# A change to a kernel

A Trainium2 kernel in Tile for eight cores. Each change is traced through the code before it is run; then its result is given, and at the end why.

## The inputs

From the reference program:

~~~python
kernel_name = 'mk_adaln_ffn_d2_seqx_r4_14c0d7'
~~~

The reference program's inputs, by name, type and shape, before any split over the cores:

~~~text
x: bfloat16 [8, 256, 256]
cond_8: bfloat16 [8, 8]
L0_cond_W_base: bfloat16 [256, 256]
L0_cond_b_base: bfloat16 [256]
L0_cond_As: bfloat16 [8, 16, 256]
L0_cond_Bs: bfloat16 [8, 256, 16]
L0_ffn_ln_g: bfloat16 [256]
L0_ffn_ln_b: bfloat16 [256]
L0_ffn_aw1: bfloat16 [256, 1024]
L0_ffn_ab1: bfloat16 [1024]
L0_ffn_aw2: bfloat16 [1024, 256]
L0_ffn_ab2: bfloat16 [256]
L0_ffn_gate_w: bfloat16 [256, 6]
L0_ffn_gate_b: bfloat16 [6]
L0_ffn_ew1: bfloat16 [6, 256, 512]
L0_ffn_eb1: bfloat16 [6, 512]
L0_ffn_ew2: bfloat16 [6, 512, 256]
L0_ffn_eb2: bfloat16 [6, 256]
L0_ffn_gens: bfloat16 [4, 256, 256]
L0_ffn_gc_w: bfloat16 [512, 1]
L0_ffn_gc_b: bfloat16 [1]
L1_cond_weight: bfloat16 [8, 256, 256]
L1_cond_mask: bfloat16 [256, 256]
L1_cond_bias: bfloat16 [256]
L1_ffn_router_w: bfloat16 [256, 14]
L1_ffn_rms_w: bfloat16 [14, 256]
L1_ffn_w1: bfloat16 [14, 256, 512]
L1_ffn_w2: bfloat16 [14, 512, 256]
L1_ffn_rms_w_s: bfloat16 [2, 256]
L1_ffn_w1_s: bfloat16 [2, 256, 512]
L1_ffn_w2_s: bfloat16 [2, 512, 256]
~~~

## The kernel

This version passes the check below. Parts that the changes do not touch are left out, as marked.

~~~python
import concourse.bass as bass
import concourse.tile as tile
from concourse import mybir
from concourse.masks import make_identity
from concourse.kernels.custom_comms.mesh import tile_mesh_allgather_device
F32 = mybir.dt.float32
BF = mybir.dt.bfloat16
AF = mybir.ActivationFunctionType
OP = mybir.AluOpType
GROUPS = [list(range(8))]
SQUARINGS = 5
def input_shard_spec():
    return {
        "x": (("core_a", "core_b", "hbm"), None, None),
        "cond_8": (("core_a", "core_b", "hbm"), None),
        "L0_ffn_gens": (("core_a", "core_b"), None, None),
    }
def kernel(tc, ins, outs):
    nc = tc.nc
    out = outs[0]
    ins = {k: v[:] for k, v in ins.items()}
    from contextlib import ExitStack
    with ExitStack() as ctx:
        cst = ctx.enter_context(tc.sbuf_pool(name="cst", bufs=1))
        wrk = ctx.enter_context(tc.sbuf_pool(name="wrk", bufs=2))
        psH = ctx.enter_context(tc.psum_pool(name="psH", bufs=5))
        psO = ctx.enter_context(tc.psum_pool(name="psO", bufs=3))
        psM = psO
        def ct(shape, dt, name):
            return cst.tile(shape, dt, name=name, tag=name)
        ident = ct([128, 128], BF, "ident")
# ... lines 32 to 37 stand in the diff
        g_sb = ct([128, 2, 256], BF, "g_sb")
        nc.sync.dma_start(out=g_sb[:], in_=ins["L0_ffn_gens"][0].rearrange("(c p) f -> p c f", p=128))
        x_sb = ct([128, 2, 256], BF, "x_sb")
        nc.scalar.dma_start(out=x_sb[:], in_=ins["x"][0].rearrange("(c p) f -> p c f", p=128))
        wb_sb = ct([128, 2, 256], BF, "wb_sb")
        nc.sync.dma_start(out=wb_sb[:], in_=ins["L0_cond_W_base"].rearrange("(c p) f -> p c f", p=128))
        as_sb = ct([128, 256], BF, "as_sb")
        nc.scalar.dma_start(out=as_sb[:], in_=ins["L0_cond_As"].rearrange("e r c -> (e r) c"))
        nc.scalar.activation(warm[:], warm[:], AF.Gelu)
        rowsA = ct([128, 128], BF, "rowsA")
        nc.vector.memset(rowsA[:], 0.0)
        rowb = ct([128, 1280], BF, "rowb")
        nc.vector.memset(rowb[:], 0.0)
        rowsB = ct([128, 128], BF, "rowsB")
        nc.vector.memset(rowsB[:], 0.0)
        eb2p = ct([128, 256], BF, "eb2p")
        nc.vector.memset(eb2p[:], 0.0)
        sel0 = ct([128, 128], BF, "sel0")
        nc.vector.memset(sel0[:], 0.0)
        nc.vector.memset(sel0[0:1, :], 1.0)
        bs_sb = ct([128, 2, 8, 16], BF, "bs_sb")
        nc.sync.dma_start(out=bs_sb[:, 0], in_=ins["L0_cond_Bs"][:, 0:128, :].rearrange("e o r -> o e r"))
        nc.scalar.dma_start(out=bs_sb[:, 1], in_=ins["L0_cond_Bs"][:, 128:256, :].rearrange("e o r -> o e r"))
        nc.sync.dma_start(out=rowb[0:1, 0:256], in_=ins["L0_cond_b_base"].unsqueeze(0))
        nc.sync.dma_start(out=rowsA[0:2, :], in_=r2(ins["L0_ffn_ln_g"]))
        nc.sync.dma_start(out=rowsA[2:4, :], in_=r2(ins["L0_ffn_ln_b"]))
        nc.sync.dma_start(out=rowsA[4:12, :], in_=r2(ins["L0_ffn_ab1"]))
        nc.sync.dma_start(out=rowsA[12:14, :], in_=r2(ins["L0_cond_b_base"]))
        gw = ct([128, 2, 6], BF, "gw")
        nc.gpsimd.dma_start(out=gw[:], in_=ins["L0_ffn_gate_w"].rearrange("(c p) e -> p c e", p=128))
        nc.gpsimd.dma_start(out=rowb[0:1, 1024:1030], in_=ins["L0_ffn_gate_b"].unsqueeze(0))
        nc.gpsimd.dma_start(out=rowsB[0:24, :], in_=ins["L0_ffn_eb1"].rearrange("e (c p) -> (e c) p", p=128))
        nc.gpsimd.dma_start(out=eb2p[0:6, :], in_=ins["L0_ffn_eb2"])
        nc.gpsimd.dma_start(out=rowb[0:1, 768:1024], in_=ins["L0_ffn_ab2"].unsqueeze(0))
        cb = ct([128, 8], BF, "cb")
        nc.gpsimd.dma_start(out=cb[:], in_=ins["cond_8"][0].partition_broadcast(128))
        aw1 = ct([128, 2, 1024], BF, "aw1")
        aw2 = ct([128, 8, 256], BF, "aw2")
        ew1 = [ct([128, 2, 512], BF, f"ew1_{e}") for e in range(6)]
        ew2 = [ct([128, 4, 256], BF, f"ew2_{e}") for e in range(6)]
        lw = ct([128, 8, 2, 256], BF, "lw")
        msk = ct([128, 2, 256], BF, "msk")
        w1 = [ct([128, 2, 512], BF, f"w1_{e}") for e in range(16)]
        w2 = [ct([128, 4, 256], BF, f"w2_{e}") for e in range(16)]
        big = []
        for c in range(2):
            big.append((aw1[:, c], ins["L0_ffn_aw1"][c * 128:(c + 1) * 128, :]))
        for c in range(2):
            big.append((aw2[:, 4 * c:4 * c + 4], ins["L0_ffn_aw2"][c * 512:(c + 1) * 512].rearrange("(c p) d -> p c d", p=128)))
        for e in range(6):
            big.append((ew1[e][:], ins["L0_ffn_ew1"][e].rearrange("(c p) h -> p c h", p=128)))
            big.append((ew2[e][:], ins["L0_ffn_ew2"][e].rearrange("(c p) d -> p c d", p=128)))
# ... lines 90 to 92 left out
        for e in range(16):
            s1 = ins["L1_ffn_w1_s"][e] if e < 2 else ins["L1_ffn_w1"][e - 2]
            s2 = ins["L1_ffn_w2_s"][e] if e < 2 else ins["L1_ffn_w2"][e - 2]
            big.append((w1[e][:], s1.rearrange("(c p) h -> p c h", p=128)))
            big.append((w2[e][:], s2.rearrange("(c p) d -> p c d", p=128)))
        DEPTH = 4
        hist = []
        for dst, src in big:
            i_ = nc.sync.dma_start(out=dst, in_=src)
            if len(hist) >= DEPTH:
                tc.add_manual_dep(i_.ins, hist[-DEPTH].ins.name, mybir.DependencyInfo(mybir.DependencyClass.Sync, mybir.DependencyReason.DATA), reason="pace")
            hist.append(i_)
        nc.gpsimd.dma_start(out=rowsB[24:52, :], in_=ins["L1_ffn_rms_w"].rearrange("e (c p) -> (e c) p", p=128))
        nc.gpsimd.dma_start(out=rowsB[52:56, :], in_=ins["L1_ffn_rms_w_s"].rearrange("e (c p) -> (e c) p", p=128))
        rowg = ct([128, 512], BF, "rowg")
        nc.vector.memset(rowg[:], 0.0)
        nc.gpsimd.dma_start(out=rowg[0:1, :], in_=ins["L0_ffn_gc_w"].rearrange("p o -> o p"))
        nc.gpsimd.dma_start(out=rowb[0:1, 256:512], in_=ins["L1_cond_bias"].unsqueeze(0))
        gcb = ct([128, 1], BF, "gcb")
        nc.gpsimd.dma_start(out=gcb[:], in_=ins["L0_ffn_gc_b"].partition_broadcast(128))
        rw = ct([128, 2, 14], BF, "rw")
        nc.gpsimd.dma_start(out=rw[:], in_=ins["L1_ffn_router_w"].rearrange("(c p) e -> p c e", p=128))
        def mm(o, l, r, s, e):
            nc.tensor.matmul(o, lhsT=l, rhs=r, start=s, stop=e)
        def tps(dst, src):
            nc.tensor.transpose(dst, src, ident[:])
        def copy_v(dst, src):
            nc.vector.tensor_copy(dst, src)
        def copy_s(dst, src):
            nc.scalar.copy(dst, src)
        def transpose256(src, name):
            ps = psM.tile([128, 2, 256], BF, name=name, tag="o")
            for c in range(2):
                for m in range(2):
                    tps(ps[:, c, m * 128:(m + 1) * 128], src[:, m, c * 128:(c + 1) * 128])
            return ps
        sc = 2.0 ** -SQUARINGS
        def ew(name, tag=None, bufs=1):
            return cst.tile([128, 2, 2, 256], BF, name=name, tag=tag or name, bufs=bufs)
        def sst(o, a, s, b):
# ... lines 133 to 185 stand in the diff
            nc.vector.tensor_copy(selL[:], E[:].rearrange("p k i (c f) -> p k (i c) f", f=128)[:, :, bass.ds((1 - vtr) * 2 + vch, 1), :].rearrange("p k a f -> p k (a f)"))
# ... lines 187 to 228 stand in the diff
            ts = slice(t * 128, (t + 1) * 128)
            py = psO.tile([128, 256], F32, name=f"py{t}", tag="o")
            for c in range(2):
# ... lines 232 to 237 stand in the diff
            nc.vector.bn_aggr(mv[:], bst[:])
# ... lines 239 to 248 stand in the diff
                tps(pz[:, c, :], z[:, c * 128:(c + 1) * 128])
# ... lines 250 to 255 stand in the diff
            nc.vector.tensor_copy(dst[..., 0:n], src_f32)
            nc.vector.tensor_tensor(out=dst[..., n:2 * n], in0=src_f32, in1=dst[..., 0:n], op=OP.subtract)
        def router_consts():
            ggf = ct([128, 2, 6], F32, "ggf")
            for c in range(2):
# ... lines 261 to 266 stand in the diff
            uf = ct([128, 6], F32, "uf")
            copy_v(uf[:], ps[:, 0:6])
            nc.vector.tensor_tensor(out=uf[:], in0=uf[:], in1=ps[:, 6:12], op=OP.add)
# ... lines 270 to 275 stand in the diff
                for c in range(2):
                    mm(ps[:, k, :], wb_sb[:, c, k * 128:(k + 1) * 128], gg[:, c, :], c == 0, False)
                mm(ps[:, k, :], as_sb[:, k * 128:(k + 1) * 128], uu[:], False, True)
# ... lines 279 to 289 stand in the diff
                    mm(ps[:, j, :], bb[:, c, j, :], gg[:, c, :], c == 0, c == 1)
            for c in range(2):
                mm(ps[:, 2, 0:6], bb[:, c, 2, :], gw[:, c, :], c == 0, False)
# ... lines 293 to 298 stand in the diff
            mv, rstd = S["mv"], S["rstd"]
            pl = psM.tile([128, 12], F32, name=f"pl{t}", tag="o")
            for c in range(2):
                mm(pl[:], xT[:, c, ts], vv[:, c, :], c == 0, c == 1)
            lg = ct([128, 8], F32, f"lg{t}")
            nc.vector.memset(lg[:, 6:8], -1e30)
            tmp = wrk.tile([128, 6], F32, name="ltmp", tag="ltmp")
            nc.vector.tensor_tensor(out=tmp[:], in0=pl[:, 0:6], in1=kk[:, 0, :], op=OP.add)
            nc.vector.tensor_tensor(out=tmp[:], in0=tmp[:], in1=pl[:, 6:12], op=OP.add)
            tm2 = wrk.tile([128, 6], F32, name="ltm2", tag="ltm2")
            nc.vector.tensor_scalar(out=tm2[:], in0=kk[:, 1, :], scalar1=mv[:, 0:1], scalar2=None, op0=OP.mult)
            nc.vector.tensor_tensor(out=tmp[:], in0=tmp[:], in1=tm2[:], op=OP.subtract)
            nc.vector.scalar_tensor_tensor(out=lg[:, 0:6], in0=tmp[:], scalar=rstd[:], in1=kk[:, 2, :], op0=OP.mult, op1=OP.add)
            m8 = wrk.tile([128, 8], F32, name="m8", tag="m8")
            nc.vector.max(m8[:], lg[:])
            d = wrk.tile([128, 1], F32, name="d", tag="d")
# ... lines 315 to 320 stand in the diff
            nc.vector.tensor_scalar(out=ge2[:], in0=lg[:, 0:6], scalar1=m8[:, 1:2], scalar2=w2_[:], op0=OP.is_ge, op1=OP.mult)
            ge1 = wrk.tile([128, 6], F32, name="ge1", tag="ge1")
            nc.vector.tensor_scalar(out=ge1[:], in0=lg[:, 0:6], scalar1=m8[:, 0:1], scalar2=th[:], op0=OP.is_ge, op1=OP.mult)
            wf = ct([128, 6], F32, f"wf{t}")
            nc.vector.tensor_tensor(out=wf[:], in0=ge1[:], in1=ge2[:], op=OP.add)
# ... lines 326 to 380 stand in the diff
            copy_v(cpb[:], ps[:, 0:56])
        cbf = ct([128, 8], F32, "cbf")
        gcbh = ct([128, 1], F32, "gcbh")
        gcB = ct([128, 2, 256], BF, "gcB")
        def gate_consts():
            nc.vector.tensor_scalar(out=gcbh[:], in0=gcb[:], scalar1=0.5, scalar2=None, op0=OP.mult)
            ps = psM.tile([128, 2, 256], F32, name="ps_gc", tag="o")
            mm(ps[:].rearrange("p a b -> p (a b)"), sel0[:], rowg[:], True, True)
            copy_s(gcB[:], ps[:])
        rr = ct([128, 2, 257], BF, "rr")
        def rotation():
            def pr(L, R, name):
                p_ = psH.tile([128, 2, 256], F32, name=name, tag="h")
                for m in range(2):
                    for k in range(2):
                        mm(p_[:, m, :], L(k)[:, m * 128:(m + 1) * 128], R(k), k == 0 and m == 0, k == 1 and m == 1)
                return p_
            r01T = ct([128, 2, 256], BF, "r01T")
            r23 = ct([128, 2, 256], BF, "r23")
            a_ = pr(lambda k: eall[:, 2 + k, :], lambda k: eall[:, k, :], "ps_r01")
# ... lines 401 to 406 stand in the diff
            junk = ct([128, 256], F32, "rgj")
# ... lines 408 to 413 stand in the diff
            junk = wrk.tile([128, 256], F32, name="laj", tag="laj")
            nc.vector.tensor_tensor_reduce(out=junk[:], in0=S["ab"][:], in1=gcB[:, 0, :], scale=0.5, scalar=gcbh[:], op0=OP.mult, op1=OP.add, accum_out=la[:])
            S["la"] = la
        def l0_tail(t):
            S = st[t]
            nb = S["nb"]
            pn = psM.tile([128, 2, 128], BF, name=f"pnT{t}", tag="o")
            for c in range(2):
# ... lines 422 to 427 stand in the diff
            th = wrk.tile([128, 1], F32, name="gth", tag="gth")
# ... lines 429 to 456 stand in the diff
            xh = st[t]["xh"]
            nc.vector.tensor_scalar(out=xs[:, 0, :], in0=xh[:, 0, :], scalar1=cpb[:, k:k + 1], scalar2=None, op0=OP.mult)
            nc.gpsimd.tensor_scalar(out=xs[:, 1, :], in0=xh[:, 1, :], scalar1=cpb[:, k + 1:k + 2], scalar2=None, op0=OP.mult)
            return xs
        def l1_head(t):
            S = st[t]
            py = psM.tile([128, 256], F32, name=f"py1{t}", tag="o")
            for c in range(2):
                mm(py[:], S["x1T"][:, c, :], wbt[:, c, :], c == 0, False)
            mm(py[:], sel0[:], rowb[:, 256:512], False, True)
# ... lines 467 to 477 stand in the diff
            xh = ct([128, 2, 128], BF, f"xh{t}")
# ... lines 479 to 484 stand in the diff
            pl = psM.tile([128, 14], F32, name=f"pl1{t}", tag="o")
            for c in range(2):
                mm(pl[:], xh[:, c, :], rw[:, c, :], c == 0, c == 1)
            sd = wrk.tile([128, 1], F32, name="sd", tag="sd")
            nc.vector.tensor_tensor(out=sd[:], in0=ms[:], in1=rs[:], op=OP.mult)
            lg = ct([128, 16], F32, f"lg1{t}")
            nc.vector.tensor_scalar(out=lg[:, 0:14], in0=pl[:], scalar1=sd[:], scalar2=None, op0=OP.mult)
# ... lines 492 to 501 stand in the diff
            num = wrk.tile([128, 15], F32, name="num", tag="num")
            nc.vector.tensor_scalar(out=num[:], in0=u[:], scalar1=-1.0, scalar2=1.0, op0=OP.mult, op1=OP.add)
            ex = wrk.tile([128, 15], F32, name="ex", tag="ex")
            nc.vector.tensor_tensor(out=ex[:], in0=num[:], in1=den[:], op=OP.mult)
            zs = wrk.tile([128, 1], F32, name="zs", tag="zs")
            nc.vector.reduce_sum(zs[:], ex[:, 0:14], axis=mybir.AxisListType.X)
            s1_ = wrk.tile([128, 1], F32, name="s1_", tag="s1_")
            nc.vector.scalar_tensor_tensor(out=s1_[:], in0=zs[:], scalar=1e-9, in1=ex[:, 14:15], op0=OP.mult, op1=OP.add)
            nc.vector.tensor_scalar(out=s1_[:], in0=s1_[:], scalar1=1.0, scalar2=None, op0=OP.add)
            nc.vector.reciprocal(s1_[:], s1_[:])
            mk = wrk.tile([128, 14], F32, name="mk", tag="mk")
            nc.vector.tensor_scalar(out=mk[:], in0=lg[:, 0:14], scalar1=m8[:, 1:2], scalar2=s1_[:], op0=OP.is_ge, op1=OP.mult)
# ... lines 514 to 567 stand in the diff
~~~

## The check

Each version is built for the chip and then run in the instruction-level simulator with its race detector on. The run must end, and the outputs must be finite and agree with the reference within bounds. A version can fail by a data race, a semaphore race, a deadlock, NaN or inf, wrong values, a read of memory that it has not written, or a refusal by the build. The simulator fills memory that was never written with NaN and refuses most reads of bytes that still belong to an earlier tile. Tile gives a tile its slot at its first write; tiles of one tag take their slots in the order in which the code first writes them, while other ready work may be reordered; a deadlock over slots is found when the kernel is built.

## Change 1, to the kernel above

~~~diff
--- before.py
+++ after.py
@@ -32,6 +32,9 @@
         make_identity(nc, ident[:])
         warm = ct([128, 1], F32, "warm")
         nc.vector.memset(warm[:], 0.0)
+        vp = nc.vector.partition_id()
+        vch = vp % 2
+        vtr = (vp // 2 + 1) % 2
         wer = ct([128, 1], BF, "wer")
         nc.gpsimd.dma_start(out=wer[:], in_=ins["cond_8"][0].unsqueeze(1).to_broadcast([8, 16]).unsqueeze(2))
         r2 = lambda ap: ap.rearrange("(c p) -> c p", p=128)
@@ -133,53 +136,56 @@
             nc.vector.scalar_tensor_tensor(out=o, in0=a, scalar=s, in1=b, op0=OP.mult, op1=OP.add)
         A = ew("A")
         A4 = ew("A4")
-        ident2 = ct([128, 128], BF, "ident2")
         iblk = ct([128, 2, 256], BF, "iblk")
         def expm_start():
             nc.vector.tensor_scalar(out=A[:, :, 0], in0=g_sb[:], scalar1=sc, scalar2=None, op0=OP.mult)
             ps = transpose256(g_sb, "ps_gT")
             nc.vector.tensor_scalar(out=A[:, :, 1], in0=ps[:], scalar1=sc, scalar2=None, op0=OP.mult)
-            nc.vector.tensor_scalar(out=A4[:], in0=A[:], scalar1=4.0, scalar2=None, op0=OP.mult)
-            nc.vector.tensor_scalar(out=ident2[:], in0=ident[:], scalar1=2.0, scalar2=None, op0=OP.mult)
+            nc.vector.tensor_scalar(out=A4[:, :, 0, :], in0=A[:, :, 0, :], scalar1=4.0, scalar2=None, op0=OP.mult)
             nc.gpsimd.memset(iblk[:], 0.0)
             for m in range(2):
                 nc.gpsimd.tensor_copy(iblk[:, m, m * 128:(m + 1) * 128], ident[:])
-        def prod2(X, Ys, name, add1=None):
-            p_ = [[psH.tile([128, 256], F32, name=f"{name}{i}{m}", tag="h") for m in range(2)] for i in range(2)]
-            for k in range(2):
-                for m in range(2):
-                    for i in range(2):
-                        if i == 1 and add1 is not None and k == m:
-                            mm(p_[i][m][:], add1[0], add1[1][:, m, i, :], k == 0, False)
-                        for n, Y in enumerate(Ys):
-                            first = k == 0 and n == 0 and not (i == 1 and add1 is not None and m == 0)
-                            mm(p_[i][m][:], X[:, k, 1 - i, m * 128:(m + 1) * 128], Y[:, k, i, :],
-                               first, k == 1 and n == len(Ys) - 1)
+        def prod(X, Ys, name):
+            p_ = [psH.tile([128, 256], F32, name=f"{name}{m}", tag="h") for m in range(2)]
+            for m in range(2):
+                for k in range(2):
+                    for n, Y in enumerate(Ys):
+                        mm(p_[m][:], X[:, k, 1, m * 128:(m + 1) * 128], Y[:, k, 0, :],
+                           k == 0 and n == 0, k == 1 and n == len(Ys) - 1)
             return p_
+        def twin(X, name):
+            pt = psM.tile([128, 2, 256], BF, name=name, tag="o")
+            for m in range(2):
+                for c in range(2):
+                    tps(pt[:, c, m * 128:(m + 1) * 128], X[:, m, 0, c * 128:(c + 1) * 128])
+            for c in range(2):
+                nc.scalar.copy(X[:, c, 1, :], pt[:, c, :])
         def expm():
-            p_ = prod2(A, [A], "ps_a2")
+            p_ = prod(A, [A], "ps_a2")
             a2 = ew("a2")
             for m in range(2):
-                nc.vector.tensor_copy(a2[:, m, 0, :], p_[0][m][:])
-                nc.scalar.copy(a2[:, m, 1, :], p_[1][m][:])
-            W = cst.tile([128, 2, 2, 256], F32, name="W", tag="W")
-            p_ = prod2(a2, [A4, a2], "ps_y")
-            for i in range(2):
-                sst(W[:, i], a2[:, i], 0.5, A[:, i])
+                nc.vector.tensor_copy(a2[:, m, 0, :], p_[m][:])
+            yield
+            twin(a2, "ps_a2T")
+            W = cst.tile([128, 2, 256], F32, name="W", tag="W")
+            sst(W[:], a2[:, :, 0], 0.5, A[:, :, 0])
+            yield
+            p_ = prod(a2, [A4, a2], "ps_y")
             E = ew("E0", "xe", 2)
             for m in range(2):
-                for i in range(2):
-                    sst(E[:, m, i, :], p_[i][m][:], 1.0 / 24, W[:, m, i, :])
+                sst(E[:, m, 0, :], p_[m][:], 1.0 / 24, W[:, m, :])
+            yield
+            twin(E, "ps_ET")
+            yield
             for s in range(SQUARINGS - 1):
-                p_ = prod2(E, [E], f"ps_s{s}", add1=(ident2[:], E))
+                p_ = prod(E, [E], f"ps_s{s}")
                 nE = ew(f"E{s + 1}", "xe", 2)
                 for m in range(2):
-                    sst(nE[:, m, 0, :], E[:, m, 0, :], 2.0, p_[0][m][:])
-                    nc.scalar.copy(nE[:, m, 1, :], p_[1][m][:])
+                    sst(nE[:, m, 0, :], E[:, m, 0, :], 2.0, p_[m][:])
+                yield
+                twin(nE, f"ps_E{s}T")
                 E = nE
-            vp = nc.vector.partition_id()
-            vch = vp % 2
-            vtr = (vp // 2 + 1) % 2
+                yield
             selL = ct([128, 2, 128], BF, "selL")
             selR = ct([128, 2, 256], BF, "selR")
             q_ = ct([128, 256], F32, "q_")
@@ -187,42 +193,44 @@
             nc.vector.tensor_copy(selR[:], E[:, :, bass.ds(vtr, 1), :].rearrange("p k a f -> p k (a f)"))
             sst(q_[:], E[:].rearrange("p k i f -> p (k i) f")[:, bass.ds(vch * 2 + vtr, 1), :].rearrange("p a f -> p (a f)"), 2.0,
                 iblk[:, bass.ds(vch, 1), :].rearrange("p a f -> p (a f)"))
+            yield
             pl_ = psH.tile([128, 256], F32, name="ps_last", tag="h")
             for k in range(2):
                 mm(pl_[:], selL[:, k, :], selR[:, k, :], k == 0, k == 1)
             emine = ct([128, 256], BF, "emine")
             nc.vector.tensor_tensor(out=emine[:], in0=pl_[:], in1=q_[:], op=OP.add)
             tile_mesh_allgather_device(tc, eall[:], emine[:], "R p f -> S p R f", replica_groups=GROUPS)
+            yield
         eall = ct([128, 8, 256], BF, "eall")
-        expm_start()
         xT = ct([128, 2, 256], BF, "xT")
-        copy_s(xT[:], transpose256(x_sb, "ps_xT")[:])
         wbT = ct([128, 2, 256], BF, "wbT")
-        copy_s(wbT[:], transpose256(wb_sb, "ps_wbT")[:])
         asT = ct([128, 2, 128], BF, "asT")
         bsT = ct([128, 256], BF, "bsT")
-        ps = psM.tile([128, 2, 128], BF, name="ps_as", tag="o")
-        for c in range(2):
-            tps(ps[:, c, :], as_sb[:, c * 128:(c + 1) * 128])
-        copy_s(asT[:], ps[:])
-        ps = psM.tile([128, 2, 128], BF, name="ps_bs", tag="o")
-        for c in range(2):
-            tps(ps[:, c, :], bs_sb[:, c].rearrange("p e r -> p (e r)"))
-        copy_s(bsT[:], ps[:].rearrange("p a b -> p (a b)"))
         wer2 = ct([128, 1], F32, "wer2")
-        nc.scalar.mul(wer2[:], wer[:], 2.0)
         hT = ct([128, 256], BF, "hT")
-        ps = psM.tile([128, 256], F32, name="ps_h", tag="o")
-        for c in range(2):
-            mm(ps[:], asT[:, c, :], xT[:, c, :], c == 0, c == 1)
-        nc.scalar.mul(hT[:], ps[:], wer2[:])
         cpk = ct([128, 16], F32, "cpk")
-        ps = psM.tile([128, 128], BF, name="ps_rowsA", tag="o")
-        tps(ps[:], rowsA[:])
-        copy_v(cpk[:], ps[:, 0:16])
         cpb = ct([128, 56], F32, "cpb")
         nhalf = ct([128, 1], F32, "nhalf")
         nc.vector.memset(nhalf[:], -0.5)
+        def cond_ab():
+            ps = psM.tile([128, 2, 128], BF, name="ps_as", tag="o")
+            for c in range(2):
+                tps(ps[:, c, :], as_sb[:, c * 128:(c + 1) * 128])
+            copy_s(asT[:], ps[:])
+            ps = psM.tile([128, 2, 128], BF, name="ps_bs", tag="o")
+            for c in range(2):
+                tps(ps[:, c, :], bs_sb[:, c].rearrange("p e r -> p (e r)"))
+            nc.scalar.mul(wer2[:], wer[:], 2.0)
+            copy_s(bsT[:], ps[:].rearrange("p a b -> p (a b)"))
+        def cond_h():
+            ps = psM.tile([128, 256], F32, name="ps_h", tag="o")
+            for c in range(2):
+                mm(ps[:], asT[:, c, :], xT[:, c, :], c == 0, c == 1)
+            nc.scalar.mul(hT[:], ps[:], wer2[:])
+        def small_a():
+            ps = psM.tile([128, 128], BF, name="ps_rowsA", tag="o")
+            tps(ps[:], rowsA[:])
+            copy_v(cpk[:], ps[:, 0:16])
         st = [dict(), dict()]
         def l0_head(t):
             S = st[t]
@@ -232,6 +240,7 @@
                 mm(py[:], xT[:, c, ts], wbT[:, c, :], c == 0, False)
             mm(py[:], hT[:, ts], bsT[:], False, False)
             mm(py[:], sel0[:], rowb[:, 0:256], False, True)
+            yield
             bst = wrk.tile([128, 6], F32, name="bst", tag="bst")
             nc.vector.bn_stats(bst[:], py[:])
             mv = ct([128, 2], F32, f"mv{t}")
@@ -239,10 +248,12 @@
             rstd = ct([128, 1], F32, f"rstd{t}")
             nc.vector.tensor_scalar(out=rstd[:], in0=mv[:, 1:2], scalar1=1e-5, scalar2=None, op0=OP.add)
             nc.gpsimd.tensor_tensor(out=rstd[:], in0=rstd[:], in1=nhalf[:], op=OP.pow)
+            yield
             z = wrk.tile([128, 256], BF, name="z", tag="z")
             nc.vector.tensor_scalar(out=z[:], in0=py[:], scalar1=mv[:, 0:1], scalar2=rstd[:], op0=OP.subtract, op1=OP.mult)
             res = ct([128, 256], F32, f"res{t}")
             nc.vector.tensor_tensor(out=res[:], in0=py[:], in1=x_sb[:, t, :], op=OP.add)
+            yield
             pz = psM.tile([128, 2, 128], BF, name=f"pz{t}", tag="o")
             xn = ct([128, 2, 128], BF, f"xn{t}")
             for c in range(2):
@@ -250,6 +261,7 @@
             for c in range(2):
                 nc.vector.tensor_scalar(out=xn[:, c, :], in0=pz[:, c, :], scalar1=cpk[:, c:c + 1], scalar2=cpk[:, 2 + c:3 + c], op0=OP.mult, op1=OP.add)
             S["xn"], S["res"], S["mv"], S["rstd"] = xn, res, mv, rstd
+            yield
         vv = ct([128, 2, 12], BF, "vv")
         kk = ct([128, 3, 6], F32, "kk")
         def hilo(dst, src_f32, n):
@@ -261,6 +273,12 @@
                 nc.vector.tensor_scalar(out=ggf[:, c, :], in0=gw[:, c, :], scalar1=cpk[:, c:c + 1], scalar2=None, op0=OP.mult)
             gg = ct([128, 2, 12], BF, "gg")
             hilo(gg, ggf[:], 6)
+            bb = ct([128, 2, 3, 128], BF, "bb")
+            for c in range(2):
+                nc.gpsimd.tensor_copy(bb[:, c, 0, :], cpk[:, 12 + c:13 + c].to_broadcast([128, 128]))
+                nc.gpsimd.memset(bb[:, c, 1, :], 1.0)
+                nc.gpsimd.tensor_copy(bb[:, c, 2, :], cpk[:, 2 + c:3 + c].to_broadcast([128, 128]))
+            yield
             ps = psM.tile([128, 12], F32, name="ps_u", tag="o")
             for c in range(2):
                 mm(ps[:], bs_sb[:, c].rearrange("p e r -> p (e r)"), gg[:, c, :], c == 0, c == 1)
@@ -270,6 +288,7 @@
             nc.vector.tensor_scalar(out=uf[:], in0=uf[:], scalar1=wer2[:], scalar2=None, op0=OP.mult)
             uu = ct([128, 12], BF, "uu")
             hilo(uu, uf[:], 6)
+            yield
             vf = ct([128, 2, 6], F32, "vf")
             ps = psM.tile([128, 2, 12], F32, name="ps_v", tag="o")
             for k in range(2):
@@ -279,11 +298,7 @@
             copy_v(vf[:], ps[:, :, 0:6])
             nc.vector.tensor_tensor(out=vf[:], in0=vf[:], in1=ps[:, :, 6:12], op=OP.add)
             hilo(vv, vf[:], 6)
-            bb = ct([128, 2, 3, 128], BF, "bb")
-            for c in range(2):
-                nc.gpsimd.tensor_copy(bb[:, c, 0, :], cpk[:, 12 + c:13 + c].to_broadcast([128, 128]))
-                nc.gpsimd.memset(bb[:, c, 1, :], 1.0)
-                nc.gpsimd.tensor_copy(bb[:, c, 2, :], cpk[:, 2 + c:3 + c].to_broadcast([128, 128]))
+            yield
             ps = psM.tile([128, 3, 12], F32, name="ps_k", tag="o")
             for j in range(2):
                 for c in range(2):
@@ -293,6 +308,7 @@
             mm(ps[:, 2, 0:6], sel0[:], rowb[:, 1024:1030], False, True)
             copy_v(kk[:], ps[:, :, 0:6])
             nc.vector.tensor_tensor(out=kk[:, 0:2, :], in0=kk[:, 0:2, :], in1=ps[:, 0:2, 6:12], op=OP.add)
+            yield
         def l0_router(t):
             S = st[t]
             ts = slice(t * 128, (t + 1) * 128)
@@ -315,6 +331,7 @@
             nc.vector.tensor_tensor(out=d[:], in0=m8[:, 0:1], in1=m8[:, 1:2], op=OP.subtract)
             th = wrk.tile([128, 1], F32, name="th", tag="th")
             nc.scalar.activation(th[:], d[:], AF.Tanh, scale=0.5)
+            yield
             w2_ = wrk.tile([128, 1], F32, name="w2_", tag="w2_")
             nc.vector.tensor_scalar(out=w2_[:], in0=th[:], scalar1=-0.5, scalar2=0.5, op0=OP.mult, op1=OP.add)
             ge2 = wrk.tile([128, 6], F32, name="ge2", tag="ge2")
@@ -326,55 +343,69 @@
             wp = ct([128, 128], BF, f"wp{t}")
             nc.gpsimd.memset(wp[:], 0.0)
             copy_v(wp[:, 0:6], wf[:])
+            yield
             pwT = psM.tile([128, 128], BF, name=f"pwT{t}", tag="o")
             tps(pwT[:], wp[:])
             wT = ct([128, 128], BF, f"wT{t}")
             copy_v(wT[:], pwT[:])
             S["wf"], S["wT"] = wf, wT
+            yield
         def gelu_chunks(hh, p_, cols, j0, n):
             for j in range(n):
                 nc.scalar.activation(hh[:, j0 + j, :], p_[:, j, :], AF.Gelu, bias=cols[:, j:j + 1])
-        def l0_abel(t):
+        def l0_ffn(t):
             S = st[t]
             xn = S["xn"]
             ah = wrk.tile([128, 8, 128], BF, name="ah", tag="ah")
-            for q in range(2):
-                p_ = psH.tile([128, 4, 128], F32, name=f"pah{t}{q}", tag="h")
-                for j in range(4):
-                    hc = q * 4 + j
-                    for c in range(2):
-                        mm(p_[:, j, :], aw1[:, c, hc * 128:(hc + 1) * 128], xn[:, c, :], c == 0, c == 1)
-                gelu_chunks(ah, p_, cpk[:, 4 + q * 4:8 + q * 4], q * 4, 4)
-            pa = psO.tile([128, 256], F32, name=f"pa{t}", tag="o")
-            for hc in range(8):
-                mm(pa[:], ah[:, hc, :], aw2[:, hc, :], hc == 0, False)
-            mm(pa[:], sel0[:], rowb[:, 768:1024], False, True)
-            ab = ct([128, 256], F32, f"ab{t}")
-            copy_v(ab[:], pa[:])
-            ra = ct([128, 256], F32, f"ra{t}")
-            nc.vector.tensor_tensor(out=ra[:], in0=pa[:], in1=S["res"][:], op=OP.add)
-            S["ab"], S["ra"] = ab, ra
-        def l0_moe(t):
-            S = st[t]
-            xn = S["xn"]
             acc = ct([128, 256], F32, f"macc{t}")
             nb = ct([128, 256], BF, f"nb{t}")
-            pw = psO.tile([128, 256], F32, name=f"pm{t}", tag="o")
-            mm(pw[:], S["wT"][:], eb2p[:], True, True)
-            copy_v(acc[:], pw[:])
-            for e in range(6):
-                p_ = psH.tile([128, 4, 128], F32, name=f"peh{t}{e}", tag="h")
+            S["nb"] = nb
+            hid = {}
+            def first(u):
+                p_ = psH.tile([128, 4, 128], F32, name=f"ph{t}{u}", tag="h")
                 for j in range(4):
                     for c in range(2):
-                        mm(p_[:, j, :], ew1[e][:, c, j * 128:(j + 1) * 128], xn[:, c, :], c == 0, c == 1)
-                hh = wrk.tile([128, 4, 128], BF, name="hh", tag="hh", bufs=3)
-                gelu_chunks(hh, p_, cpb[:, e * 4:e * 4 + 4], 0, 4)
+                        w = aw1[:, c, (u * 4 + j) * 128:(u * 4 + j + 1) * 128] if u < 2 else ew1[u - 2][:, c, j * 128:(j + 1) * 128]
+                        mm(p_[:, j, :], w, xn[:, c, :], c == 0, c == 1)
+                if u < 2:
+                    gelu_chunks(ah, p_, cpk[:, 4 + u * 4:8 + u * 4], u * 4, 4)
+                else:
+                    hid[u] = wrk.tile([128, 4, 128], BF, name="hh", tag="hh", bufs=4)
+                    gelu_chunks(hid[u], p_, cpb[:, (u - 2) * 4:(u - 2) * 4 + 4], 0, 4)
+            def second(u):
+                if u == 0:
+                    S["pa"] = psO.tile([128, 256], F32, name=f"pa{t}", tag="o")
+                if u < 2:
+                    pa = S["pa"]
+                    for j in range(4):
+                        mm(pa[:], ah[:, u * 4 + j, :], aw2[:, u * 4 + j, :], u == 0 and j == 0, False)
+                    if u == 1:
+                        mm(pa[:], sel0[:], rowb[:, 768:1024], False, True)
+                        ab = ct([128, 256], F32, f"ab{t}")
+                        copy_v(ab[:], pa[:])
+                        ra = ct([128, 256], F32, f"ra{t}")
+                        nc.vector.tensor_tensor(out=ra[:], in0=pa[:], in1=S["res"][:], op=OP.add)
+                        S["ab"], S["ra"] = ab, ra
+                        pw = psO.tile([128, 256], F32, name=f"pm{t}", tag="o")
+                        mm(pw[:], S["wT"][:], eb2p[:], True, True)
+                        copy_v(acc[:], pw[:])
+                    return
+                e = u - 2
                 po = psO.tile([128, 256], F32, name=f"pmo{t}{e}", tag="o")
                 for j in range(4):
-                    mm(po[:], hh[:, j, :], ew2[e][:, j, :], j == 0, j == 3)
+                    mm(po[:], hid[u][:, j, :], ew2[e][:, j, :], j == 0, j == 3)
                 dst = nb if e == 5 else acc
                 nc.vector.scalar_tensor_tensor(out=dst[:], in0=po[:], scalar=S["wf"][:, e:e + 1], in1=acc[:], op0=OP.mult, op1=OP.add)
-            S["nb"] = nb
+            first(0)
+            yield
+            first(1)
+            yield
+            for u in range(8):
+                if u + 2 < 8:
+                    first(u + 2)
+                    yield
+                second(u)
+                yield
         def small_b():
             ps = psM.tile([128, 128], BF, name="ps_rowsB", tag="o")
             tps(ps[:], rowsB[:])
@@ -401,6 +432,7 @@
             b_ = pr(lambda k: eall[:, 4 + k, :], lambda k: eall[:, 6 + k, :], "ps_r23")
             copy_s(r01T[:], a_[:])
             copy_v(r23[:], b_[:])
+            yield
             c_ = pr(lambda k: r01T[:, k, :], lambda k: r23[:, k, :], "ps_r")
             copy_v(rr[:, :, 0:256], c_[:])
             rg = ct([128, 2], F32, "rg")
@@ -408,6 +440,7 @@
             for k in range(2):
                 nc.vector.tensor_tensor_reduce(out=junk[:], in0=c_[:, k, :], in1=gcB[:, 1, :], scale=1.0, scalar=0.0, op0=OP.mult, op1=OP.add, accum_out=rg[:, k:k + 1])
             copy_v(rr[:, :, 256:257], rg[:].unsqueeze(2))
+            yield
         def gate_pre(t):
             S = st[t]
             la = ct([128, 1], F32, f"la{t}")
@@ -422,6 +455,7 @@
                 tps(pn[:, c, :], nb[:, c * 128:(c + 1) * 128])
             nT = ct([128, 2, 128], BF, f"nT{t}")
             copy_v(nT[:], pn[:])
+            yield
             pd = psM.tile([128, 257], F32, name=f"pd{t}", tag="o")
             for c in range(2):
                 mm(pd[:], nT[:, c, :], rr[:, c, :], c == 0, c == 1)
@@ -429,28 +463,34 @@
             nc.scalar.activation(th[:], pd[:, 256:257], AF.Tanh, bias=S["la"][:], scale=0.5)
             df = wrk.tile([128, 256], F32, name="df", tag="df")
             nc.vector.tensor_tensor(out=df[:], in0=pd[:, 0:256], in1=S["ab"][:], op=OP.subtract)
+            yield
             g = wrk.tile([128, 1], F32, name="gg_", tag="gg_")
             nc.vector.tensor_scalar(out=g[:], in0=th[:], scalar1=0.5, scalar2=0.5, op0=OP.mult, op1=OP.add)
             x1b = wrk.tile([128, 256], BF, name="x1b", tag="x1b")
             nc.vector.scalar_tensor_tensor(out=x1b[:], in0=df[:], scalar=g[:], in1=S["ra"][:], op0=OP.mult, op1=OP.add)
             x1 = ct([128, 256], F32, f"x1{t}")
             nc.vector.scalar_tensor_tensor(out=x1[:], in0=df[:], scalar=g[:], in1=S["ra"][:], op0=OP.mult, op1=OP.add)
+            yield
             px = psM.tile([128, 2, 128], BF, name=f"pxT{t}", tag="o")
             for c in range(2):
                 tps(px[:, c, :], x1b[:, c * 128:(c + 1) * 128])
             x1T = ct([128, 2, 128], BF, f"x1T{t}")
             copy_v(x1T[:], px[:])
             S["x1"], S["x1T"] = x1, x1T
+            yield
         wbt = ct([128, 2, 256], BF, "wbt")
         def l1_weights():
             copy_v(cbf[:], cb[:])
             acc = ct([128, 2, 256], F32, "wacc")
             nc.vector.tensor_scalar(out=acc[:], in0=lw[:, 0], scalar1=cbf[:, 0:1], scalar2=None, op0=OP.mult)
             for g in range(1, 8):
+                yield
                 nc.vector.scalar_tensor_tensor(out=acc[:], in0=lw[:, g], scalar=cbf[:, g:g + 1], in1=acc[:], op0=OP.mult, op1=OP.add)
             wbo = ct([128, 2, 256], BF, "wbo")
             nc.vector.tensor_tensor(out=wbo[:], in0=acc[:], in1=msk[:], op=OP.mult)
+            yield
             copy_v(wbt[:], transpose256(wbo, "ps_wbt")[:])
+            yield
         def scaled(t, e):
             k = 52 + e * 2 if e < 2 else 24 + (e - 2) * 2
             xs = wrk.tile([128, 2, 128], BF, name="xs", tag="xs", bufs=4)
@@ -467,11 +507,15 @@
             junk = wrk.tile([128, 256], BF, name="junk", tag="junk")
             ms = ct([128, 1], F32, f"ms{t}")
             nc.scalar.activation(junk[:], py[:], AF.Square, accum_out=ms[:])
+            yield
             nc.vector.tensor_scalar(out=ms[:], in0=ms[:], scalar1=1.0 / 256, scalar2=1.1920929e-07, op0=OP.mult, op1=OP.add)
             rs = ct([128, 1], F32, f"rs{t}")
             nc.gpsimd.tensor_tensor(out=rs[:], in0=ms[:], in1=nhalf[:], op=OP.pow)
+            yield
+            yield
             z = wrk.tile([128, 256], BF, name="z1", tag="z")
             nc.vector.tensor_scalar(out=z[:], in0=py[:], scalar1=rs[:], scalar2=None, op0=OP.mult)
+            yield
             pz = psM.tile([128, 2, 128], BF, name=f"pz1{t}", tag="o")
             for c in range(2):
                 tps(pz[:, c, :], z[:, c * 128:(c + 1) * 128])
@@ -479,6 +523,7 @@
             copy_v(xh[:], pz[:])
             S["xh"] = xh
             S["ms"], S["rs"] = ms, rs
+            yield
         def l1_router(t):
             S = st[t]
             xh, ms, rs = S["xh"], S["ms"], S["rs"]
@@ -492,10 +537,12 @@
             m8 = wrk.tile([128, 8], F32, name="m81", tag="m8")
             nc.vector.max(m8[:], lg[:, 0:14])
             copy_v(lg[:, 14:15], m8[:, 1:2])
+            yield
             dd = wrk.tile([128, 15], F32, name="dd", tag="dd")
             nc.vector.tensor_scalar(out=dd[:], in0=lg[:, 0:15], scalar1=m8[:, 0:1], scalar2=-0.5, op0=OP.subtract, op1=OP.mult)
             u = wrk.tile([128, 15], F32, name="u", tag="u")
             nc.scalar.activation(u[:], dd[:], AF.Tanh)
+            yield
             den = wrk.tile([128, 15], F32, name="den", tag="den")
             nc.vector.tensor_scalar(out=den[:], in0=u[:], scalar1=1.0, scalar2=None, op0=OP.add)
             nc.vector.reciprocal(den[:], den[:])
@@ -514,54 +561,97 @@
             wt = ct([128, 14], F32, f"wt{t}")
             nc.vector.tensor_tensor(out=wt[:], in0=mk[:], in1=ex[:, 0:14], op=OP.mult)
             S["wt"] = wt
+            yield
         def l1_ffn(t):
             S = st[t]
-            xh = S["xh"]
             acc = ct([128, 256], F32, f"acc{t}")
-            po = None
-            for e in range(16):
-                xs = scaled(t, e)
+            xs, hid = {}, {}
+            def first(e):
                 p_ = psH.tile([128, 4, 128], F32, name=f"p1h{t}{e}", tag="h")
                 for j in range(4):
                     for c in range(2):
-                        mm(p_[:, j, :], w1[e][:, c, j * 128:(j + 1) * 128], xs[:, c, :], c == 0, c == 1)
-                hh = wrk.tile([128, 4, 128], BF, name="h1", tag="hh", bufs=3)
-                nc.scalar.activation(hh[:], p_[:], AF.Silu)
+                        mm(p_[:, j, :], w1[e][:, c, j * 128:(j + 1) * 128], xs[e][:, c, :], c == 0, c == 1)
+                hid[e] = wrk.tile([128, 4, 128], BF, name="h1", tag="hh", bufs=4)
+                nc.scalar.activation(hid[e][:], p_[:], AF.Silu)
+            def second(e):
                 if e != 1:
-                    po = psO.tile([128, 256], F32, name=f"po{t}{e}", tag="o")
+                    S["po"] = psO.tile([128, 256], F32, name=f"po{t}{e}", tag="o")
+                po = S["po"]
                 for j in range(4):
-                    mm(po[:], hh[:, j, :], w2[e][:, j, :], e != 1 and j == 0, e >= 1 and j == 3)
+                    mm(po[:], hid[e][:, j, :], w2[e][:, j, :], e != 1 and j == 0, e >= 1 and j == 3)
                 if e == 1:
                     nc.vector.tensor_tensor(out=acc[:], in0=po[:], in1=S["x1"][:], op=OP.add)
                 elif e >= 2:
-                    dst = acc
-                    if e == 15:
-                        dst = ct([128, 256], BF, f"fin{t}")
-                    nc.vector.scalar_tensor_tensor(out=dst[:], in0=po[:], scalar=S["wt"][:, e - 2:e - 1], in1=acc[:], op0=OP.mult, op1=OP.add)
+                    S["fin"] = acc if e < 15 else ct([128, 256], BF, f"fin{t}")
+                    nc.vector.scalar_tensor_tensor(out=S["fin"][:], in0=po[:], scalar=S["wt"][:, e - 2:e - 1], in1=acc[:], op0=OP.mult, op1=OP.add)
+            for e in range(3):
+                xs[e] = scaled(t, e)
+            first(0)
+            yield
+            first(1)
+            yield
+            for e in range(16):
+                if e + 3 < 16:
+                    xs[e + 3] = scaled(t, e + 3)
+                if e + 2 < 16:
+                    first(e + 2)
+                    yield
+                second(e)
+                yield
             ev = ct([128, 8, 256], BF, f"ev{t}")
-            tile_mesh_allgather_device(tc, ev[:], dst[:], "R p f -> S p R f", replica_groups=GROUPS)
+            tile_mesh_allgather_device(tc, ev[:], S["fin"][:], "R p f -> S p R f", replica_groups=GROUPS)
             nc.sync.dma_start(out=out[:, t * 128:(t + 1) * 128, :].rearrange("r p f -> p r f"), in_=ev[:])
-        l0_head(0)
-        router_consts()
-        l0_router(0)
-        l0_head(1)
-        l0_router(1)
-        expm()
-        l0_abel(0)
-        small_b()
-        gate_consts()
-        gate_pre(0)
-        l0_moe(0)
-        rotation()
-        l1_weights()
-        l0_tail(0)
-        l1_head(0)
-        l0_abel(1)
-        gate_pre(1)
-        l0_moe(1)
-        l1_router(0)
-        l0_tail(1)
-        l1_head(1)
-        l1_ffn(0)
-        l1_router(1)
-        l1_ffn(1)
+            yield
+        def seq(*gens):
+            for g in gens:
+                if isinstance(g, int):
+                    for _ in range(g):
+                        yield
+                else:
+                    yield from g
+        def call(f, *a):
+            f(*a)
+            yield
+        def lazy(f, *a):
+            yield from f(*a)
+        def step(*gens):
+            for g in gens:
+                next(g, None)
+        def run(main, *sides):
+            for _ in main:
+                step(*sides)
+        def drain(*gens):
+            for g in gens:
+                for _ in g:
+                    pass
+        def rowsT():
+            small_a()
+            yield
+        with tc.manual_schedule(engines={mybir.EngineType.PE, mybir.EngineType.Activation, mybir.EngineType.DVE, mybir.EngineType.Pool}):
+            expm_start()
+            copy_s(xT[:], transpose256(x_sb, "ps_xT")[:])
+            copy_s(wbT[:], transpose256(wb_sb, "ps_wbT")[:])
+            X = expm()
+            H0, H1 = l0_head(0), l0_head(1)
+            cond_ab()
+            step(X)
+            cond_h()
+            step(X)
+            step(H0)
+            small_a()
+            step(H0, X, H1, H0, H1, X, H0, X, H1, H0, X, H1)
+            RC = seq(lazy(router_consts), lazy(l0_router, 0), lazy(l0_router, 1))
+            step(RC, X, RC, H1, X)
+            small_b()
+            side = seq(call(gate_consts), 6, call(gate_pre, 0))
+            run(l0_ffn(0), X, RC, side)
+            drain(X, RC, side)
+            LW = lazy(l1_weights)
+            T0 = seq(1, rotation(), l0_tail(0), l1_head(0))
+            side = seq(6, call(gate_pre, 1))
+            run(l0_ffn(1), T0, LW, side)
+            drain(T0, LW, side)
+            T1 = seq(l1_router(0), l0_tail(1), l1_head(1), l1_router(1))
+            run(l1_ffn(0), T1)
+            drain(T1)
+            run(l1_ffn(1))
~~~

### Trace

1. Hunks in order.
 - Top: `vp`, `vch`, `vtr` move to the start (DVE registers).
 - Expm: `prod2` becomes `prod` (two "h" tiles) plus `twin` (one "o" tile, two ACT copies into index 1). `W` shrinks to [128,2,256], `A4` is written only at index 0, `ident2` goes, and yields appear.
 - Conditioning: the inline blocks become `cond_ab`, `cond_h`, `small_a`.
 - `l0_head`, `router_consts`, `l0_router`: yields, with `bb` moved earlier.
 - `l0_abel` and `l0_moe` merge into `l0_ffn`, units 0 to 7, tag "hh" at 4 buffers.
 - `rotation`, `l0_tail`, `l1_weights`, `l1_head`, `l1_router`: yields.
 - `l1_ffn`: `first`/`second` pipelining, with "xs" taken three ahead.
 - Tail: `seq`, `run`, `drain`, and a program order inside `tc.manual_schedule` for PE, ACT, DVE, Pool.

2. Is the `prod` algebra right? `lhsT` is `X[:, k, 1, ...]`, the transpose, so the product is X @ Y from index 0. `twin` sends block (m, c) of `X[:, m, 0, c*128:...]` to `pt[:, c, m*128:...]`, which is X^T, then copies it to index 1. `E0` = A + a2/2 + a2(4A + a2)/24, and each squaring is 2E + E^2. Only index 0 of `A4` is read. `E4` gets its twin before `selL` and `selR` together read both indices. The algebra agrees with the series.

3. Are the "o" slots (3) enough before the first run? X gives a2, then its twin and W; H0 allocates `py0`. In the long `step`, H1 allocates `py1` (two live). H0's third segment ends `py0`; X's twin and `pz0` then each sit beside `py1` only. The peak is two or three, and each tile's last reader precedes the allocation that needs its slot. "h" tiles open and close inside one segment, at most two at once against five.

4. Does `S["wT"]` exist when `second(1)` of `l0_ffn(0)` reads it? RC has done two segments (`gg`/`bb`, `uu`). Main yield 1 gives `vv`, 2 gives `kk`, 3 runs router 0 to `th`, 4 to `wp`, 5 writes `wT` and sets `S["wT"]`. `second(1)` runs after yield 5. It closes by one step.

5. Is `gate_pre(0)` too early? `gate_consts` runs at yield 1, six idle steps fill yields 2 to 7, and `gate_pre(0)` runs at yield 8. `S["ab"]` is set in `second(1)`, before yield 6. `gcB` and `gcbh` were written at yield 1. Closed.

6. Does X finish before `rotation` reads `eall`? Eight of X's segments are done at the run's start. Yields 1 to 4 do squarings s=2 and s=3, yield 5 does `selL`, `selR`, `q_`, and yield 6 does `emine` and the allgather. `rotation` belongs to the second run, so `eall` has its writer first.

7. SBUF rings: "hh" has units u, u+1, u+2 live, three of four, in both FFNs. For "xs", `first(e+2)` consumes while `scaled(t, e+3)` fills, so two or three of four. "xe" holds E and nE in two slots. "z", "m8" and "df" hold one or two tiles at a time. No ring overfills.

8. Second run: `run(l0_ffn(1), T0, LW, side)`, with `T0 = seq(1, rotation(), l0_tail(0), l1_head(0))` and `LW = lazy(l1_weights)`. Which comes first, the write of `wbt` or its read? Main yields 2 + 6*2 + 2 = 16 times, so both advance at least 16 steps.
 T0: step 1 is the integer. `rotation` has two yields, steps 2 and 3. `l0_tail(0)` has four (after `nT`, `df`, `x1`, `x1T`), steps 4 to 7. Step 8 enters `l1_head(0)`, and before its first yield emits `mm(py[:], S["x1T"][:, c, :], wbt[:, c, :], c == 0, False)`.
 LW: step 1 does `cbf` and group 0 and stops at the loop's yield for g=1. Step k does g=k-1: step 2 g=1, step 4 g=3, step 7 g=6. Step 8 does g=7 and `wbo`, then yields. Step 9 does `copy_v(wbt[:], transpose256(wbo, "ps_wbt")[:])`.

9. Can another write of `wbt` come before step 8? It is made by `wbt = ct([128, 2, 256], BF, "wbt")` under its own tag, and the only printed writer is the copy in `l1_weights`. No earlier `step` touches LW; it is created right before this run. Within step 8, `step(*sides)` advances T0 before LW, and LW's eighth segment stops at `wbo` anyway. Could a yield be hidden? The hunk headers count them: the `rotation` hunks add one line each, the `l0_tail` hunks one and three (the latter's six additions include three in `l1_weights`). The count stands.

10. Consequence: in program order the `py1` matmul reads `wbt` before any instruction has written it. Tile derives a RAW edge only from an earlier write, so nothing makes this read wait for the step-9 copy; the later copy becomes a write after a read. The removed order called `l1_weights()` fully before `l1_head(0)`, and that ordering is gone. The tile has no slot at the read, since a slot comes with the first write, so the access hits bytes never written for `wbt`.

11. Remaining places. `gate_pre(1)` runs at yield 7, after `S["ab"]` of t=1. In `l1_ffn(0)`, `l1_router(0)` finishes at yield 3 while `S["wt"]` is first used in `second(2)`, later. `S["xh"]` is set by the drain of T0 before `scaled(0, 0)`. No second fault appears.

12. Weighing: slots, rings and algebra hold, and the only fault found is the `wbt` read one step ahead of its write. It is fixed by generator counts and so certain on every schedule. The forecast is a read of memory never written. Less likely, the builder reports the slotless read itself, or the NaN fill is seen first as NaN.

Verdict before the run: it reads memory that it has not written, or goes out of bounds (chance of passing: 4 in 100).

### Result

The version read memory that it had not written, or went out of bounds.

~~~text
concourse.bass_interp.WorkerFailure: Worker process crashed during simulation: 1 (exit code 1), 2 (exit code 1), 3 (exit code 1), 4 (exit code 1), 5 (exit code 1), 6 (exit code 1), 7 (exit code 1), 8 (exit code 1)
Worker 1 raised RuntimeError: Attempt to read data for sbuf tensor wbt_284 (id: 91) accessed memory that's uninitialized
(The other workers' errors are in this exception's `raised`, and on stderr.)
~~~

## Trying a fix

Step 8 found it. The tensor `wbt_284` that worker 1 reports is `wbt`: T0's eighth step reads it, LW's ninth writes it. Since `step` advances T0 first, one idle step still loses; `l1_head(0)` needs two, entering at step 10.

~~~diff
--- before.py
+++ after.py
@@ -648,5 +648,5 @@
             drain(X, RC, side)
             LW = lazy(l1_weights)
-            T0 = seq(1, rotation(), l0_tail(0), l1_head(0))
+            T0 = seq(1, rotation(), l0_tail(0), 2, l1_head(0))
             side = seq(6, call(gate_pre, 1))
             run(l0_ffn(1), T0, LW, side)
~~~

LW copies into `wbt` at step 9, and `py1` first reads it at step 10. `l1_head(0)` now ends at step 14 of 16. Its `py1` stays live over steps 10 to 13 beside one `po` tile at a time, and `pz1` follows, so the three "o" slots suffice. The remaining risk is a fault in the later runs that the first one hid; counts there appear sound. Chance of passing: 88 in 100.

The patched version passed the check.

The run confirms that entering `l1_head(0)` two steps later cures the fault; the patched version was not run on a chip. It keeps the interleaving and gives up only two earlier steps of `l1_head(0)`, which still ends inside the second run. With LW listed ahead of T0 in `run(l0_ffn(1), T0, LW, side)`, one idle step would do by the counts. The risk named in the forecast did not come about.

## Why change 1 failed

The order in which the generators are advanced is the program order here. Tile takes dependencies from accesses already traced, so a read gets a RAW edge only from writes that precede it in that order. Before the change, `l1_weights()` ran whole ahead of `l1_head(0)`, which protected the weights.

A chip (not run) would multiply by whatever those bytes held before the copy, which is not the weights, so its output would be harmed too.

The trace in hindsight. Right cause. Steps 8 and 9 decided it, and the recount agrees with their order of read and write.

Step 11 is false in "`S["xh"]` is set by the drain of T0": T0 had 1 + 2 + 4 + 5 = 12 steps, so `xh` is set at step 12 inside the 16-step run, and the drain adds nothing. In the patched version it is step 14. The ordering it defended still holds. Step 8 is false in "both advance at least 16 steps": each generator is called 16 times, but T0 ended after 12 steps and LW after 9. The finding does not rest on that sentence.

The doubt in step 12 is settled: the build accepted the kernel, and the simulator refused the read before any NaN was reported. The patched version passed, which bears out step 11's view that no second fault was there for the check to find.

To carry over. When straight-line kernel code is split into generators advanced in lockstep, count each generator's yields and check that the step writing a shared tile comes before the step reading it, or is the same step with the writing generator advanced first; here the write came one step after the read, and the `drain` after the run had nothing left to do.
